# A change to a kernel

A Trainium2 kernel in raw Bass. Each change is traced through the code before it is run; then its result is given, and at the end why.

## The inputs

The reference program's inputs, by name, type and shape:

~~~text
x: float32 [625, 768]
src: int32 [10000]
dst: int32 [10000]
edge_type_4: int32 [10000]
L0_gnn_W1: float32 [4, 768, 768]
L0_gnn_root1: float32 [768, 768]
L0_gnn_b1: float32 [768]
L0_gnn_W2: float32 [4, 768, 768]
L0_gnn_root2: float32 [768, 768]
L0_gnn_b2: float32 [768]
L0_gnn_W3: float32 [4, 768, 768]
L0_gnn_root3: float32 [768, 768]
L0_gnn_b3: float32 [768]
L1_gnn_W1: float32 [768, 768]
L1_gnn_b1: float32 [768]
L1_gnn_W2: float32 [768, 768]
L1_gnn_b2: float32 [768]
L2_gnn_W1: float32 [768, 1024]
L2_gnn_a_src1: float32 [4, 256]
L2_gnn_a_dst1: float32 [4, 256]
L2_gnn_b1: float32 [1024]
L2_gnn_g1: float32 [1024]
L2_gnn_be1: float32 [1024]
L2_gnn_Wr1: float32 [768, 1024]
L2_gnn_br1: float32 [1024]
L2_gnn_W2: float32 [1024, 768]
L2_gnn_a_src2: float32 [1, 768]
L2_gnn_a_dst2: float32 [1, 768]
L2_gnn_b2: float32 [768]
L2_gnn_g2: float32 [768]
L2_gnn_be2: float32 [768]
L2_gnn_Wr2: float32 [1024, 768]
L2_gnn_br2: float32 [768]
L3_gnn_W1: float32 [768, 768]
L3_gnn_a_src1: float32 [8, 96]
L3_gnn_a_dst1: float32 [8, 96]
L3_gnn_b1: float32 [768]
L3_gnn_W2: float32 [768, 768]
L3_gnn_a_src2: float32 [1, 768]
L3_gnn_a_dst2: float32 [1, 768]
L3_gnn_b2: float32 [768]
~~~

## The kernel

This version passes the check below. Parts that the changes do not touch are left out, as marked.

~~~python
from contextlib import ExitStack
import concourse.bass as bass
from concourse import mybir
F32 = mybir.dt.float32
F32R = mybir.dt.float32r
BF16 = mybir.dt.bfloat16
FP16 = mybir.dt.float16
I32 = mybir.dt.int32
I16 = mybir.dt.int16
ALU = mybir.AluOpType
ACT = mybir.ActivationFunctionType
AX = mybir.AxisListType
# ... lines 13 to 65 left out
class Attention:
    def __init__(self, before, heads, c, k, pieces, residual, chunk, loops, events, kept):
# ... lines 68 to 86 left out
        self.unit0 = g.unit0 + len(g.units) if g else 0
# ... lines 88 to 123 left out
    def out_bank(self, u):
        return u % self.out_banks
# ... lines 126 to 130 left out
Q2 = Attention(Q1, HEADS3, C3, KC, PIECES, False, BASE_L3, False, PAIR_EVENTS, {})
# ... lines 132 to 150 left out
class Memory:
    def __init__(self, nc):
# ... lines 153 to 174 left out
        self.xh = at("xT_hi", [128, KC, NX], F32R, x)
# ... lines 176 to 237 left out
        self.before = at("strictly_before", [128, BP], BF16, tail + 3072)
# ... lines 239 to 311 left out
def program(nc, x, src, dst, etype, weights, rgcn_bias, gcn_bias, vec, out):
    ctx = ExitStack()
    with ctx:
        nc.disable_value_cache = True
        mem = Memory(nc)
        ps = ctx.enter_context(nc.psum_tensor("psum", [128, 8 * 512], F32))
# ... lines 318 to 406 left out
        def bank(b, a=0, e=512, p=BP):
            return ps[0:p, b * 512 + a:b * 512 + e]
        def rows(t, m, a, e):
            return t[0:BP, m, a:e]
        def nodes(m):
            return slice(m * BP, (m + 1) * BP)
        def unit(k, m, i):
            return [(c, m) for c in range(i * (k // 2), (i + 1) * (k // 2))]
        def unit_out(t, u):
            return t[:, u[0][0]:u[-1][0] + 1, nodes(u[0][1])]
# ... lines 417 to 480 left out
        cols_kept = sem("cols_kept")
# ... lines 482 to 494 left out
        part_read = sem("part_read")
# ... lines 496 to 555 left out
        def unit_bank(q, u):
            a, width = q.units[u]
            return bank(q.out_bank(u), 0, width)
# ... lines 559 to 636 left out
        def _(pool):
# ... lines 638 to 811 left out
            def unit_bias(h):
                pool.wait_ge(part_read, Q2.unit0 + h + 1)
# ... lines 814 to 833 left out
        def _(act):
# ... lines 835 to 913 left out
            for step in plan:
                if step[0] == "turn":
                    turn_hi(0, KC, mem.xh, ACT.Copy, step[1])
# ... lines 917 to 982 left out
            for m in range(NB):
                turn_hi(UNITS, KC, mem.xh, ACT.Relu, m, FIRST_BANKS)
            for l in range(1, RLAYERS):
# ... lines 986 to 996 left out
                if l < RLAYERS - 1:
                    for m in range(NB):
                        turn_hi(l * UNITS + UNITS, KC, mem.xh, ACT.Relu, m, WIDE_BANKS)
# ... lines 1000 to 1017 left out
            in_steps((std(0), 0), (norm(0, x_nat, x_res), 1), (hi(T_L1 - UNITS, KC, mem.xh, banks=WIDE_BANKS), 2))
# ... lines 1019 to 1023 left out
            def turn_hi_g(p):
                act.wait_ge(turned, T_L1 + p + 1)
                u = unit(KC, *G_UNITS[p])
                nc.scalar.activation(unit_out(mem.xh, u), unit_in(G_BANKS[p], u), ACT.Relu).then_inc(xT_hi_ready, 1)
# ... lines 1028 to 1139 left out
            def out_scaled(q, u, dest):
                act.wait_ge(z_ready, (u if q.index == 0 else len(Q0.units) + u // 2) + 1)
                act.wait_ge(part_done, q.unit0 + u + 1)
# ... lines 1143 to 1148 left out
                nc.scalar.activation(dest, bank(q.out_bank(u), 0, width), ACT.Copy, scale=z).then_inc(part_read, 1)
# ... lines 1150 to 1158 left out
            in_steps((std(1), 0), (hi(T_Q[0], KC, mem.xh), 1), (norm(1, x_nat, x_res), 0))
# ... lines 1160 to 1211 left out
            for s in range(NB + 2):
# ... lines 1213 to 1220 left out
                if 0 <= s - 2 < NB:
                    turn_hi(T_Q[2], KC, mem.xh, ACT.Copy, s - 2)
# ... lines 1223 to 1242 left out
            def turn_hi_x3(n):
# ... lines 1244 to 1246 left out
                nc.scalar.activation(unit_out(mem.xh, u), unit_in(X3_BANKS[n], u), ACT.Copy).then_inc(xT_hi_ready, 1)
            def head_read(h):
# ... lines 1249 to 1252 left out
                ins.then_inc(part_read, 1)
# ... lines 1254 to 1289 left out
        def _(dve):
# ... lines 1291 to 1413 left out
            for step in plan:
# ... lines 1415 to 1422 left out
                elif step[0] == "lower":
                    turn_lo(0, KC, mem.xh, mem.xl, False, step[1])
# ... lines 1425 to 1450 left out
            def extra_columns():
                for t in (mem.xh, mem.xl):
# ... lines 1453 to 1531 left out
            def lo(t, k=KC, relu=False, banks=RING_BANKS):
                dst = (mem.xh, mem.xl) if k == KC else (mem.xh8, mem.xl8)
# ... lines 1534 to 1567 left out
            def counts_with_loops(m):
# ... lines 1569 to 1572 left out
                v = mem.cf[0:BP, m, nodes(m)]
# ... lines 1574 to 1732 left out
            def masks(n):
# ... lines 1734 to 1741 left out
                if a <= m * BP < e:
# ... lines 1743 to 1745 left out
                    ins = nc.vector.tensor_scalar(mem.mask_plain[0:BP, m, nodes(m)], mem.diag[0:BP, :], 0.0, NEG,
# ... lines 1747 to 1763 left out
            def turn_lo_g(p):
                dve.wait_ge(xT_hi_ready, T_L1 + p + 1)
                u = unit(KC, *G_UNITS[p])
                nc.vector.scalar_tensor_tensor(unit_out(mem.xl, u), unit_in(G_BANKS[p], u), 0.0,
                                               unit_out(mem.xh, u).bitcast(F32), ALU.max, ALU.subtract
# ... lines 1769 to 1793 left out
            for m in range(NB):
                v = mem.cnt_loop[0:BP, m, nodes(m)]
# ... lines 1796 to 1845 left out
            def probs(q, tiles):
                cnt = mem.cnt_loop if q.loops else mem.ctot
                end = [i for i, part in enumerate(q.parts) if part[0] < q.turns_within(tiles)][-1] + 1
                for v, j, c0, c1 in q.parts[parts_made[q.index]:end]:
# ... lines 1850 to 1852 left out
                    if i >= 0 and c0 == 0:
                        if not q.by_head:
                            dve.wait_ge(part_done, q.unit0 + i + 1)
                        elif i % NB == NB - 1:
                            dve.wait_ge(part_done, q.unit0 + i // NB + 1)
# ... lines 1858 to 1860 left out
                    nc.vector.scalar_tensor_tensor(blocks(p_tile(q, j))[:, c0:c1, :], t, 1.0, cnt[0:BP, c0:c1, nodes(b)],
                                                   ALU.min, ALU.mult).then_inc(prob_ready, 1)
                parts_made[q.index] = max(parts_made[q.index], end)
            def score(q, h, k):
                if k == 0:
                    dve.wait_ge(pair_sent, q.head0 + h - HEADS2 + 1)
                    dve.wait_ge(flat_kept, q.head0 + h - HEADS2 + 1)
                    if q.by_head and h >= 2:
                        dve.wait_ge(part_done, q.unit0 + h - 1)
# ... lines 1870 to 1889 left out
            def q0_stat(b, f):
                dve.wait_ge(part_read, 4 * b + 2 * f + 2)
# ... lines 1892 to 1928 left out
            for j in range(4 * NB + 7):
                if j + 3 < 4 * NB:
                    steep_or_flat(Q0, j + 3)
                if j < 4 * NB:
                    h, b = Q0.tiles[j]
                    dve.wait_ge(part_done, j + 1)
                    inverse(mem.z[0:BP, b, h:h + 1], bank(Q0.out_bank(j), C2, C2 + 1), False).then_inc(z_ready, 1)
# ... lines 1936 to 1951 left out
            def q1_stat(b, half):
                dve.wait_ge(part_read, Q1.unit0 + 2 * b + half + 1)
# ... lines 1954 to 1973 left out
            for s in range(NB + 2):
                if s < NB:
                    dve.wait_ge(part_done, Q1.unit0 + 2 * s + 1)
                    inverse(mem.z[0:BP, s, 0:1], bank(Q1.out_bank(2 * s), HW, HW + 1), False).then_inc(z_ready, 1)
                    q1_stat(s, 0)
                if 0 <= s - 2 < NB:
                    turn_lo(T_Q[2], KC, mem.xh, mem.xl, False, s - 2)
# ... lines 1981 to 1987 left out
            def head_z(h):
                dve.wait_ge(part_done, Q2.unit0 + h + 1)
                if h >= 2:
                    dve.wait_ge(part_read, Q2.unit0 + h - 1)
                inverse(mem.z[0:BP, :, h % 2], head_out(h)[:, :, C3], True).then_inc(z_ready, 1)
            def last_head():
                e, t, z = mem.elu[0:BP, LAST % 2, :, :], strip(LAST), mem.z[0:BP, :, LAST % 2:LAST % 2 + 1]
                dve.wait_ge(part_done, Q2.unit0 + HEADS3)
# ... lines 1996 to 2001 left out
            def turn_lo_x3(n):
# ... lines 2003 to 2005 left out
                nc.vector.tensor_tensor(unit_out(mem.xl, u), unit_in(X3_BANKS[n], u), unit_out(mem.xh, u).bitcast(F32),
# ... lines 2007 to 2027 left out
            dve.sem_inc(part_read, 1)
            def last_half(b, half):
                dve.wait_ge(part_done, Q3.unit0 + 2 * b + half + 1)
# ... lines 2031 to 2033 left out
                link(nc.vector.scalar_tensor_tensor(t, bank(Q3.out_bank(2 * b + half), 0, HW), mem.z[0:BP, b, 0:1],
                                                    x_res(b, a, a + HW), ALU.mult, ALU.add))
                dve.sem_inc(part_read, 1)
# ... lines 2037 to 2044 left out
            for s in range(NB):
                dve.wait_ge(part_done, Q3.unit0 + 2 * s + 1)
                link(inverse(mem.z[0:BP, s, 0:1], bank(Q3.out_bank(2 * s), HW, HW + 1), True))
# ... lines 2048 to 2055 left out
        def _(pe):
# ... lines 2057 to 2069 left out
            def gemm_block(o, xh, xl, m, k, c, static, width, stop, owed=False, cols=nodes):
                for j in range(k):
# ... lines 2072 to 2074 left out
                    h, l, wh, wl = xh[:, j, cols(m)], xl[:, j, cols(m)], mem.wh_pads[:, slot, 0:width], mem.wl_pads[:, slot, 0:width]
# ... lines 2076 to 2083 left out
            def aggregate(counts, s, slot, i, after_gemm, free=None, width=HW):
                pe.wait_ge(h_lo_ready, i + 1)
                p = span(s)
                for m in range(NB):
                    if s == 0 and free is not None:
                        pe.wait_ge(out_read, free + m + 1)
                    o, a = bank(m, 0, width), counts[0:p, s, nodes(m)]
# ... lines 2091 to 2102 left out
            def gcn_sum(layer, f, m):
# ... lines 2104 to 2110 left out
                for s in range(NB):
                    a = mem.ch[0:span(s), s, nodes(m)]
# ... lines 2113 to 2150 left out
            def early(f, m, load):
                pe.wait_ge(early_read, f * NB + m)
                o = bank(7, 0, HW)
                for j in range(KC):
# ... lines 2155 to 2157 left out
                    h, l, wh, wl = mem.xh[:, j, nodes(m)], mem.xl[:, j, nodes(m)], mem.wh[:, c % WRING, :], mem.wl[:, c % WRING, :]
# ... lines 2159 to 2241 left out
            def root(l, f, m):
# ... lines 2243 to 2245 left out
                gemm_block(bank(ring_bank(u), 0, HW), mem.xh, mem.xl, m, KC, l * L0_CHUNKS + k0, k0, HW, True
# ... lines 2247 to 2261 left out
            def product(l, f, i):
# ... lines 2263 to 2270 left out
                gemm_block(bank(ring_bank(u), 0, HW, span(s)), mem.xh, mem.xl, s, KC, l * L0_CHUNKS + k0, k0, HW, True,
# ... lines 2272 to 2324 left out
            def gcn_product(layer, f, s):
# ... lines 2326 to 2337 left out
                gemm_block(bank(ring_bank(n), 0, HW, span(s)), mem.xh, mem.xl, s, KC, c, c, HW, True,
# ... lines 2339 to 2357 left out
            def mask_row(n):
# ... lines 2359 to 2362 left out
                for s in range(a // BP, e // BP):
                    ins = nc.tensor.matmul(bank(7, s * BP - a, s * BP - a + BP), mem.ch[0:BP, s, nodes(m)].bitcast(F32),
# ... lines 2365 to 2397 left out
            def first_piece(q, xh, xl, u0, m):
                pe.wait_ge(xT_lo_ready, u0 + (NB + m + 1 if q.index == 3 else 2 * (m + 1)))
                if q.index in (1, 2):
                    before = LAYERS[q.index - 1]
                    if q.banks[m] < before.out_banks:
                        last = max(u for u in range(len(before.units)) if before.out_bank(u) == q.banks[m])
                        pe.wait_ge(part_read, before.unit0 + last + 1)
# ... lines 2405 to 2409 left out
                gemm_block(bank(q.banks[m], 0, width), xh, xl, m, q.k, q.chunk, q.chunk, width, True).then_inc(gemm_done, 1)
                owed[0] = m == NB - 1
            def chunk_block(q, xh, xl, piece, j, m):
# ... lines 2413 to 2421 left out
                o, h, l = bank(q.banks[g], 0, width), xh[:, j, nodes(m)], xl[:, j, nodes(m)]
# ... lines 2423 to 2433 left out
            def residual_unit(q, xh, xl, i):
# ... lines 2435 to 2438 left out
                gemm_block(bank(q.banks[g], 0, width), xh, xl, m, q.k, c, c, width, True, owed=owed[0]).then_inc(gemm_done, 1)
# ... lines 2440 to 2478 left out
                for i in (1, 0):
                    for p, e, a, z in score_pieces(pair_col(q, h, i), N + 1):
                        ins = nc.tensor.matmul(ps[0:BP, p:e], mem.both_parts[0:4, i:i + 1].to_broadcast([4, BP]),
                                               kept_columns(h)[:, a:z], start=True, stop=True)
                    if i and apart(q, h):
                        ins.then_inc(flat_sent, 1)
                ins.then_inc(pair_sent, 1)
            def turn_tile(q, j):
                pe.wait_ge(g_ready, j + 1)
                ring = len(q.turn_banks)
                for c in range(NB):
                    n = j * NB + c
                    v = n // 4
                    if n % 4 == 0:
                        if v >= ring:
                            pe.wait_ge(prob_ready, q.parts_of_turn(v - ring))
                        else:
                            pe.wait_ge(max_done, q.heads * NB)
                    nc.tensor.transpose(turned_part(q, v, n, n + 1), g_tile(q, j)[:, nodes(c)], mem.ident[0:BP, 0:BP]
                                        ).then_inc(g_turned, 1)
            def sum_unit(q, j, u):
                h, b = q.tiles[j]
                a, width = q.units[u]
                if u >= q.out_banks:
                    pe.wait_ge(part_read, q.unit0 + u - q.out_banks + 1)
                for k in range(NB):
                    if q.index and u == 0:
                        pe.wait_ge(tile_ready, made_by_vector(q, 0, k))
                    p = blocks(p_tile(q, j))[:, k, :] if q.index == 0 else source_tile(q, h, k)[:, nodes(b)]
                    ins = nc.tensor.matmul(bank(q.out_bank(u), 0, width), p, feat_flat(q, k, a, a + width),
                                           start=(k == 0), stop=(k == NB - 1), skip_group_check=True)
                    if owed[0]:
                        ins.then_inc(w_used, 1)
                        owed[0] = False
                return ins
            def sum_tile(q, j, between=None):
                if q.index == 0:
                    pe.wait_ge(prob_ready, q.parts_of_tile(j))
                else:
                    pe.wait_ge(tile_ready, made_by_vector(q, 0, 0))
                if j == 0:
                    pe.wait_ge(gemm_read, q.gemm0 + NB * len(q.pieces))
                    if q.loops:
                        pe.wait_ge(feat_biased, NB * (q.index + 1))
                if q.index == 3 and j == 0:
                    for k in range(NB):
                        pe.wait_ge(tile_ready, made_by_vector(q, 0, k))
                        for u in range(2):
                            a, width = q.units[u]
                            ins = nc.tensor.matmul(bank(q.out_bank(u), 0, width), source_tile(q, 0, k)[:, nodes(0)],
                                                   feat_flat(q, k, a, a + width), start=(k == 0), stop=(k == NB - 1),
                                                   skip_group_check=True)
                            if owed[0]:
                                ins.then_inc(w_used, 1)
                                owed[0] = False
                            if k == NB - 1:
                                ins.then_inc(part_done, 1)
                elif q.heads == 1:
                    sum_unit(q, j, 2 * j).then_inc(part_done, 1)
                    if between is not None:
                        between()
                    sum_unit(q, j, 2 * j + 1).then_inc(part_done, 1)
                else:
                    sum_unit(q, j, j).then_inc(part_done, 1)
            def sum_head(h, first, end):
                if h == 0 and first == 0:
                    pe.wait_ge(gemm_read, Q2.gemm0 + NB * len(Q2.pieces))
                elif h >= 2 and first == 0:
                    pe.wait_ge(part_read, Q2.unit0 + h - 1)
                for k in range(first, end):
                    if h and k >= NB - LATE:
                        pe.wait_ge(late_ready, made_late(h, k))
                    else:
                        pe.wait_ge(tile_ready, made_by_vector(Q2, h, k))
                    for b in range(NB):
                        ins = nc.tensor.matmul(bank(Q2.out_bank(h), b * Q2.w, b * Q2.w + Q2.w), source_tile(Q2, h, k)[:, nodes(b)],
                                               feat_flat(Q2, k, h * Q2.w, h * Q2.w + Q2.w), start=(k == 0 and b == 0),
                                               stop=(k == NB - 1), skip_group_check=True)
                        if owed[0]:
                            ins.then_inc(w_used, 1)
# ... lines 2559 to 2564 stand in the diff
                    pe.wait_ge(layer_ready, NB + LAST)
                    pe.wait_ge(last_ready, 1)
                else:
                    pe.wait_ge(layer_ready, NB + 4)
                    pe.wait_ge(cols_kept, Q2.head0 + HEADS3 - HEADS2)
                    if n >= 2:
                        pe.wait_ge(tile_scored, scored(Q2, LAST, NB - 1))
                used = [p for p in range(n) if X3_BANKS[p] == X3_BANKS[n]]
                if used:
                    pe.wait_ge(xT_lo_ready, T_Q[3] + used[-1] + 1)
                b = X3_BANKS[n] * 512
                for j, (c, _) in enumerate(unit(KC, m, i)):
                    ins = nc.tensor.transpose(ps[:, b + j * BP:b + (j + 1) * BP], of(mem.resid)(m, c), mem.ident[0:BP, 0:BP])
                ins.then_inc(turned, 1)
            def chunks_and_scores(q, xh, xl):
                def events(p):
                    for what, h in q.events.get(p, ()):
                        if what == "scores":
                            turn_scores(q)
                        elif what == "row":
                            send_row(q, h)
                        elif what == "turn":
                            turn_columns(q, h)
                        else:
                            send_columns(q, h)
                p, whole = 0, q.k - 2
                for piece in range(1, len(q.pieces)):
                    for j in range(whole):
                        for m in range(NB):
                            events(p)
                            chunk_block(q, xh, xl, piece, j, m)
                            p += 1
                    for m in range(NB):
                        for j in range(whole, q.k):
                            events(p)
                            chunk_block(q, xh, xl, piece, j, m)
                            p += 1
            def turn_unit(column, u0, n, k, banks):
                used = [p for p in range(n) if turn_bank(p, banks) == turn_bank(n, banks)]
                if used:
                    pe.wait_ge(xT_lo_ready, u0 + used[-1] + 1)
                b = turn_bank(n, banks) * 512
                for j, (c, _) in enumerate(unit(k, n // 2, n % 2)):
                    ins = nc.tensor.transpose(ps[:, b + j * BP:b + (j + 1) * BP], column(n // 2, c), mem.ident[0:BP, 0:BP])
                ins.then_inc(turned, 1)
            def q0_begin(m):
                first_piece(Q0, mem.xh, mem.xl, T_Q[0], m)
            turn_q0 = turn_normed(1, T_Q[0])
            for m in range(NB):
                if m == NB - 1:
                    pe.wait_ge(mask_read, 2 * NB)
                    turn_q0(0)
                gcn_sum(1, 1, m)
            for m in range(NB):
                if m < NB - 1:
                    turn_q0(m + 1)
                q0_begin(m)
            chunks_and_scores(Q0, mem.xh, mem.xl)
            def turn_x8(n):
                pe.wait_ge(layer_ready, n // 2 + 1)
                if n < 2:
                    pe.wait_ge(gemm_read, Q0.gemm0 + NB * len(Q0.pieces) + (15 if n else 10))
                turn_unit(of(mem.resid), T_Q[1], n, K8, X8_BANKS)
            for i, tiles in ((0, (0, 1)), (1, (2,)), (2, ()), (3, ())):
                residual_unit(Q0, mem.xh, mem.xl, i)
                for j in tiles:
                    turn_tile(Q0, j)
            for j in range(4 * NB):
                sum_tile(Q0, j)
                if j + 3 < 4 * NB:
                    turn_tile(Q0, j + 3)
                for i in Q0_BESIDE.get(j, ()):
                    residual_unit(Q0, mem.xh, mem.xl, i)
                if j in X8_AT:
                    turn_x8(X8_AT[j])
            def q1_first(m):
                first_piece(Q1, mem.xh8, mem.xl8, T_Q[1], m)
            q1_first(0)
            turn_x8(6)
            turn_x8(7)
            q1_first(1)
            q1_first(2)
            turn_x8(8)
            turn_x8(9)
            q1_first(3)
            q1_first(4)
            chunks_and_scores(Q1, mem.xh8, mem.xl8)
            def turn_x2(m):
                if m == 0:
                    pe.wait_ge(tile_scored, scored(Q1, 0, NB - 1))
                turn_normed(4, T_Q[2])(m)
            def q2_first(m):
                first_piece(Q2, mem.xh, mem.xl, T_Q[2], m)
            for i in range(NB + 1):
                residual_unit(Q1, mem.xh8, mem.xl8, i)
            for b in range(NB):
                if b + 1 < NB:
                    residual_unit(Q1, mem.xh8, mem.xl8, NB + b + 1)
                sum_tile(Q1, b, (lambda: turn_x2(b - 2)) if b >= 2 else None)
            q2_first(0)
            q2_first(1)
            turn_x2(3)
            q2_first(2)
            q2_first(3)
            turn_x2(4)
            q2_first(4)
            chunks_and_scores(Q2, mem.xh, mem.xl)
            send_row(Q2, 1)
            turn_columns(Q2, 1)
            for h in range(HEADS3):
                if h == LAST:
                    for n in range(NB):
                        turn_x3(n)
                if h + 2 < HEADS3:
                    send_row(Q2, h + 2)
                if h < LAST:
                    send_columns(Q2, h + 1)
# ... lines 2682 to 2687 stand in the diff
            chunks_and_scores(Q3, mem.xh, mem.xl)
            for j in range(NB):
                sum_tile(Q3, j)
def lay_chunks(mats):
    import numpy as np
    out = []
    for w, pieces in mats:
        for a, width in pieces:
            for k in range(w.shape[0] // 128):
                c = np.zeros((128, HW), w.dtype)
                c[:, :width] = w[k * 128:(k + 1) * 128, a:a + width]
                out.append(c)
    return out
def weight_stream(i):
    import numpy as np
    chunks = []
    for layer in "123":
        w, root = i["L0_gnn_W" + layer], i["L0_gnn_root" + layer]
        rel = [w[r] for r in range(NREL)]
        if layer == "1":
            chunks += lay_chunks([(root, PIECES)])
        for piece in PIECES:
            for m in rel if layer == "1" else rel + [root]:
                chunks += lay_chunks([(m, [piece])])
    for n in ("L1_gnn_W1", "L1_gnn_W2"):
        chunks += lay_chunks([(i[n], PIECES)])
    for n in ("L2_gnn_W1", "L2_gnn_Wr1"):
        chunks += lay_chunks([(i[n], PIECES1)])
    for n in ("L2_gnn_W2", "L2_gnn_Wr2"):
        chunks += lay_chunks([(i[n], PIECES)])
    for n in ("L3_gnn_W1", "L3_gnn_W2"):
        chunks += lay_chunks([(i[n], PIECES)])
    return np.ascontiguousarray(np.stack(chunks))
VECTORS = ["L2_gnn_a_src1", "L2_gnn_a_dst1", "L2_gnn_b1", "L2_gnn_g1", "L2_gnn_be1", "L2_gnn_br1",
           "L2_gnn_a_src2", "L2_gnn_a_dst2", "L2_gnn_b2", "L2_gnn_g2", "L2_gnn_be2", "L2_gnn_br2",
           "L3_gnn_a_src1", "L3_gnn_a_dst1", "L3_gnn_b1", "L3_gnn_a_src2", "L3_gnn_a_dst2", "L3_gnn_b2"]
def kernel(**inputs):
    import numpy as np
    import concourse.bacc as bacc
    from concourse.bass_utils import run_bass_kernel_spmd as run
    i = {name: np.asarray(a) for name, a in inputs.items()}
    arrays = {
        "x_dram": i["x"], "src_dram": i["src"], "dst_dram": i["dst"], "edge_type_dram": i["edge_type_4"],
        "weights_dram": weight_stream(i),
        "rgcn_bias_dram": np.stack([i["L0_gnn_b" + layer] for layer in "123"]),
        "gcn_bias_dram": np.stack([i["L1_gnn_b1"], i["L1_gnn_b2"]]),
    }
    for name in VECTORS:
        arrays[name + "_dram"] = i[name].reshape(-1)
    arrays = {name: np.ascontiguousarray(a) for name, a in arrays.items()}
    nc = bacc.Bacc("TRN2", target_bir_lowering=False, num_devices=1)
    aps = [nc.dram_tensor(name, a.shape, mybir.dt.from_np(a.dtype), kind="ExternalInput").ap()
           for name, a in arrays.items()]
    out = nc.dram_tensor("out_dram", (N, D), F32, kind="ExternalOutput").ap()
    program(nc, *aps[:7], dict(zip(VECTORS, aps[7:])), out)
    r = run(nc, [arrays], core_ids=[0])
    return r.results[0]["out_dram"]
~~~

## The check

Each version is built for the chip and then run in the instruction-level simulator with its race detector on. The run must end, and the outputs must be finite and agree with the reference within bounds. A version can fail by a data race, a semaphore race, a deadlock, NaN or inf, wrong values, a read of memory that it has not written, or a refusal by the build. The simulator fills memory that was never written with NaN and refuses most reads of bytes that still belong to an earlier tile. The race detector takes semaphore waits and drains, with what follows from them, as order. Queue order serves between TensorE's matmuls and transposes, except in the row-tile case below; on another engine it does not order a compute instruction's write after an earlier compute instruction's read, whatever the distance. It also counts as data races, when nothing orders them, two engines on one PSUM bank and 32-partition quadrant, reads included; two matmuls from different row tiles of one tiling mode into one bank and quadrant; and two Pool instructions in which different Q7 cores both read or both write the same 16 partitions, the cores being counted from each operand's start partition. A wait on an engine's compute instruction covers its earlier compute instructions. Most reads of SBUF or PSUM bytes last written under another tensor's name are refused, padding included.

## Change 1, to the kernel above

~~~diff
--- before.py
+++ after.py
@@ -2559,6 +2559,10 @@
                             owed[0] = False
                 if end == NB:
                     ins.then_inc(part_done, 1)
+            def keep_clock(h):
+                pe.wait_ge(part_read, Q2.unit0 + h)
+                for i in range(8):
+                    nc.tensor.matmul(bank(Q2.out_bank(h + 1), 0, 384), mem.xh[:, 0, nodes(0)], mem.xh[:, 1, 0:384], start=True, stop=True)
             def turn_x3(n):
                 m, i = X3_UNITS[n]
                 if i:
@@ -2682,6 +2686,8 @@
                 sum_head(h, 0, NB)
                 if h + 2 < HEADS3:
                     turn_columns(Q2, h + 2)
+                    if h:
+                        keep_clock(h)
             def q3_begin(m):
                 first_piece(Q3, mem.xh, mem.xl, T_Q[3], m)
             in_steps((lambda m: turn_x3(NB + m), 0), (q3_begin, 2))
~~~

### Trace

1. Hunks.
   - Hunk one adds `keep_clock(h)`. It waits on `part_read`, then issues eight matmuls that read `mem.xh` chunks 0 and 1 and write columns 0 to 383 of `Q2.out_bank(h + 1)`. It increments nothing.
   - Hunk two calls it in the Q2 head loop after `sum_head(h, 0, NB)` and `turn_columns(Q2, h + 2)`, for h >= 1 with h + 2 < HEADS3.

2. Which bank is hit? `out_bank` is `u % self.out_banks`. The count for Q2 is left out. `sum_head` waits `pe.wait_ge(part_read, Q2.unit0 + h - 1)` for h >= 2 before it writes its bank, so it requires heads 0 to h-2 to have been read: the bank alternates over two, or over more with slack. For h=1 the filler waits unit0+1 (head 0 read) and writes the bank of head 2. `sum_head(2)` later waits the same unit0+1 for the same bank. For h=2 both wait unit0+2 for head 3's bank. For the last call, h=HEADS3-3, the bank is that of LAST-1 and the value again equals that of `sum_head(h+1)`. So the filler starts under exactly the condition under which the bank may already be overwritten.

3. Does that value cover both readers of the old head? ACT increments in `head_read` (`ins.then_inc(part_read, 1)`). VectorE also reads the bank, in `head_z`: `inverse(mem.z[0:BP, :, h % 2], head_out(h)[:, :, C3], True).then_inc(z_ready, 1)`. `head_z(h)` waits on `part_read` at unit0+h-1 before it reuses z slot h % 2, so `head_read` consumes z and follows `head_z`. The body of `head_read` is partly left out, but the threshold is the one that guards the real sum, so neither reader gains a new overlap.

4. Could the filler corrupt head h, just summed and perhaps being read? Head h sits in `out_bank(h)`, the filler in `out_bank(h+1)`. With two or more banks these differ, so there is no bank conflict with ACT or VectorE reading head h.

5. Does the junk survive into head h+1? `sum_head(h+1)` uses `start=(k == 0 and b == 0)`. By the Trainium skill's PSUM page that first matmul clears the bits of the whole 2 KiB bank over the quadrants it writes. Both write BP partitions, so the quadrants are the same. Blocks b=1 to 4 at k=0 then overwrite and k=1 onwards adds. The filler's bits are gone. Order between filler and sum is TensorE to TensorE; the TensorE page states matmuls complete in program order.

6. Operand legality. The stationary operand is `mem.xh[:, 0, nodes(0)]`, 128 by BP, F32R; the moving operand is 128 by 384, also F32R; the output is 384 fp32, 1536 bytes of a 2048-byte bank. Both inputs start at partition 0 and neither comes from PSUM. `gemm_block` already multiplies slices of `mem.xh` as stationary. A moving operand from `xh` differs in role only, and 384 is below 512.

7. Who wrote these bytes? `turn_hi(T_Q[2], KC, mem.xh, ACT.Copy, s - 2)` fills all chunks, and `first_piece(Q2, ...)` waits `xT_lo_ready` for each m from 0 to 4 on TensorE before the heads. `turn_lo` reads `mem.xh` after it is written, so that wait orders the ACT writes too.

8. Is `xh` overwritten meanwhile? The next printed writer is `turn_hi_x3`, fed by `turn_x3`, issued from h == LAST on, after every filler; its `turned` increment covers the earlier TensorE reads. The address table is left out, so an alias cannot be excluded outright. `turn_x3` runs before `sum_head(LAST)`, though, so tiles of the last head cannot live in the part of `xh` written then.

9. Does the earlier wait make a cycle? Previously TensorE issued `send_row(Q2, h+3)` and `send_columns(Q2, h+2)` before waiting unit0+h. Now it waits first. `head_read(h-1)` needs `part_done` of head h-1 and z, both given by work already issued. For h=1, scores of head 2 need `pair_sent` from `send_columns(2)` in iteration 1, already issued. `score(h+2)` waits `pair_sent` for h+2, now behind the filler, and also `part_done` of head h. A cycle needs `head_z(h-1)` or `head_read(h-1)` to be queued after work that waits for a send now behind the filler, such as `score(h+2)` or its flat copy; that interleave is left out, while `head_z(h-1)` becomes ready a head earlier, beside `score(h+1)`.

10. Weighing: a pass is forecast. The riskiest access is the filler's write to `out_bank(h+1)`, closed by `pe.wait_ge(part_read, Q2.unit0 + h)`, with the `start` in `sum_head` clearing its trace. What remains is the unseen ACT and VectorE queue order (deadlock), then an unseen alias of `xh`.

Verdict before the run: it passes the check (chance of passing: 69 in 100).

### Result

The version passed the check. It also gave the right result on a Trainium2 chip.

## Why change 1 passed

A near version failed with a data race:

~~~text
PsumBankConflict: PSUM bank conflict (core 0): Activation READ(psum) and the earlier PE WRITE(psum) both use PSUM bank 3, partitions 0-31, and nothing orders them: the earlier instruction is PE instruction #6762 and engine Activation is only synchronized with PE instructions through #6754.
Prior Instruction I-17156 :  PE Matmult out=[dt.float32@psum_set+1664:[[4096, 125], [1, 384]]] in=[dt.float32r@xT_hi_54_set+627:[[3762, 128], [1, 384]], dt.float32r@xT_hi_54_set:[[3762, 128], [1, 125]]] start_tensor_calc=True stop_tensor_calc=True tile_size=(128, 128) tile_position=(0, 0) 
[cut]
~~~

From that version to this one:

~~~diff
--- before.py
+++ after.py
@@ -2560,7 +2560,8 @@
                 if end == NB:
                     ins.then_inc(part_done, 1)
-            def keep_clock():
+            def keep_clock(h):
+                pe.wait_ge(part_read, Q2.unit0 + h)
                 for i in range(8):
-                    nc.tensor.matmul(bank(3, 128, 512), mem.xh[:, 0, nodes(0)], mem.xh[:, 1, 0:384], start=True, stop=True)
+                    nc.tensor.matmul(bank(Q2.out_bank(h + 1), 0, 384), mem.xh[:, 0, nodes(0)], mem.xh[:, 1, 0:384], start=True, stop=True)
             def turn_x3(n):
                 m, i = X3_UNITS[n]
@@ -2687,5 +2688,5 @@
                     turn_columns(Q2, h + 2)
                     if h:
-                        keep_clock()
+                        keep_clock(h)
             def q3_begin(m):
                 first_piece(Q3, mem.xh, mem.xl, T_Q[3], m)
~~~

The riskiest new access is the filler's write to `bank(Q2.out_bank(h + 1), 0, 384)`. It is guarded by `pe.wait_ge(part_read, Q2.unit0 + h)`, exactly the threshold `sum_head(h + 1)` uses before it writes that bank. The bank is therefore already free for TensorE. The following sum starts with `start=(k == 0 and b == 0)`; by the Trainium skill's PSUM page this clears the bits of the whole bank over the written quadrants, so nothing of the filler is added.

The near version had no wait and wrote `bank(3, 128, 512)`. Its message shows offset 1664, which is 3 * 512 + 128. Activation was reading bank 3 while synchronized with TensorE only through #6754. The write is #6762, eight later; likely the last of the eight fillers. The message does not name the Activation read.

Starting at column 128 could not help: the deciding rule, in the check and on the PSUM page, is that two engines on one bank and quadrant collide whichever columns they touch. The change moves the write to a bank TensorE is about to own and waits for its reader.

The trace in hindsight. Steps 2 and 5 decided it: the filler for h=1 and `sum_head(2)` both wait for unit0+1, h=2 and `sum_head(3)` for unit0+2, and the sum's start clears the junk. Step 3 rested on the partly omitted body of `head_read`, steps 2 and 4 on an unprinted bank count, step 8 on the omitted addresses, and step 9 left the VectorE interleave open. The pass settles the doubts of steps 8 and 9 for the simulator: no harmful alias and no deadlock. The chip run also ended with the right result.

To carry over. When filler matmuls are added, check that their whole PSUM bank is free of readers on other engines, not merely the chosen columns, that they wait for a release no earlier than the one the next real group there waits for, and that this group begins with a start that clears the bank's bits.
